# Later schedule for the second image's mean and variance, with the scalar engine's squaring order at the batch boundary

A Trainium2 kernel in raw Bass, reviewed for correctness before it was run.

## The reference

~~~python
import numpy as np
import jax
import jax.numpy as jnp
def _softmax(x, axis=-1):
    return jax.nn.softmax(x, axis=axis)
def _gelu(x):
    return jax.nn.gelu(x, approximate=True)
def _silu(x):
    return jax.nn.silu(x)
def _sigmoid(x):
    return jax.nn.sigmoid(x)
def _layernorm(x, axis=-1, eps=1e-05):
    m = jnp.mean(x, axis=axis, keepdims=True)
    v = jnp.var(x, axis=axis, keepdims=True)
    return (x - m) / jnp.sqrt(v + eps)
def _scatter_add(tgt, idx, src, axis=0):
    return tgt.at[idx].add(src)
def _segment_sum(src, seg, n):
    return jax.ops.segment_sum(src, seg, n)
kernel_name = 'mk_conv_preact_d1_conv_nhwc384_r2_3da043'
def setup_inputs(seed: int=0):
    np.random.seed(seed)
    _w = jnp.asarray
    def _rec_inputs():
        import jax
        import jax.numpy as jnp
        _gk = jax.random.key(seed)
        x = 0.0001064 + 1 * jax.random.normal(jax.random.fold_in(_gk, 1), (2, 128, 128, 192), jnp.float32)
        return x
    x = _rec_inputs()
    def _L0_conv_setup():
        import jax, jax.numpy as jnp
        import numpy as np
        WINDOW = (1, 5, 20)
        FILL = 1.0
        def box_sum(x, axis, w):
            if w == 1:
                return x
            lo = w // 2
            hi = w - lo - 1
            xm = jnp.moveaxis(x, axis, -1)
            shp = xm.shape
            xr = xm.reshape(-1, 1, shp[-1])
            k = jnp.ones((1, 1, w), x.dtype)
            y = jax.lax.conv_general_dilated(xr, k, window_strides=(1,), padding=[(lo, hi)])
            return jnp.moveaxis(y.reshape(shp), -1, axis)
        key = jax.random.key(seed)
        x = jax.random.normal(key, (2, 128, 128, 192), dtype=jnp.float32)
        return {'x': x}
    _L0_conv_all = _L0_conv_setup()
    _L0_conv_in = {k: v for k, v in _L0_conv_all.items() if k in ()}
    del _L0_conv_all
    return {'x': x}
def reference(x):
    import jax
    import jax.numpy as jnp
    def _L0_conv_ref(x):
        import jax, jax.numpy as jnp
        import numpy as np
        WINDOW = (1, 5, 20)
        FILL = 1.0
        def box_sum(x, axis, w):
            if w == 1:
                return x
            lo = w // 2
            hi = w - lo - 1
            xm = jnp.moveaxis(x, axis, -1)
            shp = xm.shape
            xr = xm.reshape(-1, 1, shp[-1])
            k = jnp.ones((1, 1, w), x.dtype)
            y = jax.lax.conv_general_dilated(xr, k, window_strides=(1,), padding=[(lo, hi)])
            return jnp.moveaxis(y.reshape(shp), -1, axis)
        w0, w1, w2 = WINDOW
        s = box_sum(box_sum(x, 1, w0), 2, w1)
        num = box_sum(s * s, 3, w2)
        d = box_sum(box_sum(box_sum(x * x, 1, w0), 2, w1), 3, w2)
        c0 = box_sum(jnp.ones((x.shape[1],), x.dtype), 0, w0)
        c1 = box_sum(jnp.ones((x.shape[2],), x.dtype), 0, w1)
        norm = c0[:, None] * c1[None, :]
        denum = d * norm[None, :, :, None]
        return jnp.nan_to_num(num / denum, nan=FILL)
    def _gn(v, G=32, eps=1e-05):
        B_, H_, W_, C_ = v.shape
        g = v.reshape(B_, H_, W_, G, C_ // G)
        m = jnp.mean(g, axis=(1, 2, 4), keepdims=True)
        s = jnp.var(g, axis=(1, 2, 4), keepdims=True)
        return ((g - m) / jnp.sqrt(s + eps)).reshape(v.shape)
    def _ln_c(v, eps=1e-06):
        m = jnp.mean(v, axis=-1, keepdims=True)
        s = jnp.var(v, axis=-1, keepdims=True)
        return (v - m) / jnp.sqrt(s + eps)
    def _ln_t(v, eps=1e-05):
        m = jnp.mean(v, axis=-1, keepdims=True)
        s = jnp.var(v, axis=-1, keepdims=True)
        return (v - m) / jnp.sqrt(s + eps)
    def _to_tokens(v):
        B_, H_, W_, C_ = v.shape
        return v.reshape(B_, H_ * W_, C_)
    def _from_tokens(t, like):
        return t.reshape(like.shape)
    x = x + _L0_conv_ref(_gn(x))
    return x
_drawn_inputs = setup_inputs
def setup_inputs(seed=0):
    import zlib
    import numpy as np
    out = dict(_drawn_inputs(seed))
    spreads = {}
    factors = {}
    for name, (base, spread) in spreads.items():
        noise = np.random.default_rng([zlib.crc32(name.encode()), seed]).standard_normal(out[name].shape)
        drawn = base * np.exp(spread * noise) if base else spread * noise
        out[name] = jnp.asarray(drawn.astype(out[name].dtype))
    for name, factor in factors.items():
        out[name] = (out[name] * factor).astype(out[name].dtype)
    return out
~~~

## The kernel before

This version passed the check below.

~~~python
from contextlib import ExitStack
import concourse.bass as bass
from concourse import mybir
F32 = mybir.dt.float32
ALU = mybir.AluOpType
ACT = mybir.ActivationFunctionType
AX = mybir.AxisListType
BATCH, ROWS, W, C = 2, 128, 128, 192
GROUPS = 32
GC = C // GROUPS
W_WIN, C_WIN = 5, 20
W_LO = W_WIN // 2
C_LO = C_WIN // 2
C_HI = C_WIN - C_LO - 1
EPS = 1e-5
TINY = 1e-26
CA = 128
CB = C - CA
NA = CA + C_LO
B0 = CA - C_HI - 1
NB = C - B0
PAIR = 2
STEP = 8
PPS = STEP // PAIR
STEPS = ROWS // STEP
TOTAL = BATCH * STEPS
PAIRS = STEPS * PPS
PCOLS = PAIR * C
TILES = PCOLS // 128
QUAD = 2
RING = 4
AHEAD = ((3,), (4,), (5,), (6,)), ((), (4,), (5,), (6, 7))
NONE = ((), (), (), ())
RAW = 10
SLOTS = RAW + STEPS
HOME = (RAW, 0)
LOADS = 8
LOAD_STEPS = STEPS // LOADS
SUMMED = PPS - 1
PADDED = C_LO + C + C_HI
SUM_STEPS = 2
KEEP_WARM = 32
BLOCK = 32
BLOCKS = ROWS // BLOCK
SPB = BLOCK // STEP
LATE_SETS = ((0, 3), (1, 2))
TRIPLES = (2 * BLOCKS, 2 * len(LATE_SETS))
COUNT = tuple(ROWS * GC // n for n in TRIPLES)
ACT_GROUPS = 8
DVE_GROUPS = GROUPS - ACT_GROUPS
ACT_COUNT = ROWS * GC
FROM = (7, 10)
REST = 12
LEFT = [(0, g) for g in range(PPS * (REST - FROM[0]), DVE_GROUPS)] \
    + [(1, g) for g in range(PPS * (REST - FROM[1]), DVE_GROUPS)]
MEASURED = REST + -(-len(LEFT) // (2 * PPS))
ACT_FROM = 10
ACT_SUMS = 4
ACT_STEPS = 2 * ACT_GROUPS // ACT_SUMS
POOL_FROM, POOL_TO = 10, 14
MEAN_AT, SQUARES_AT, VAR_AT = (STEPS - 2, 3), (STEPS - 1, 0), (STEPS - 1, 1)
TK=2
def static(v):
    return isinstance(v, int)
def wait_count(eng, sem, count):
    if not static(count) or count > 0:
        eng.wait_ge(sem, count)
def window_ratio_kernel(nc, x, out):
    ctx = ExitStack()
    with ctx:
        sb = lambda name, shape: ctx.enter_context(nc.sbuf_tensor(name, shape, F32))
        ps = lambda name: ctx.enter_context(nc.psum_tensor(name, [128, 512], F32))
        sem = lambda name: ctx.enter_context(nc.semaphore(name))
        xs = sb("xs", [128, SLOTS * STEP, C])
        xc = sb("xc", [128, RING, PCOLS])
        xc2 = sb("xc2", [128, RING, PCOLS])
        s2 = [sb(f"s2_{i}", [128, PCOLS]) for i in range(2)]
        u = [sb(f"u_{i}", [128, PCOLS]) for i in range(2)]
        q = [sb(f"q_{i}", [128, PCOLS]) for i in range(2)]
        t1 = sb("t1", [128, PPS, PCOLS])
        t2 = sb("t2", [128, QUAD, PCOLS])
        b5 = sb("b5", [128, W])
        b5d = sb("b5d", [128, W])
        b20a = sb("b20a", [128, NA])
        b20b = sb("b20b", [128, PAIR, NB])
        b20a_r = [sb(f"b20a_r{b}", [128, NA]) for b in range(BATCH)]
        b20b_r = [sb(f"b20b_r{b}", [128, PAIR, NB]) for b in range(BATCH)]
        mean_c = [sb(f"mean_c{b}", [128, C]) for b in range(BATCH)]
        averager = [sb(f"averager{b}", [128, 128]) for b in range(BATCH)]
        c1_row = sb("c1_row", [128, W])
        c1_mean = sb("c1_mean", [128, PCOLS])
        tiny_bias = sb("tiny_bias", [128, 1])
        wins = sb("wins", [128, 2, PAIR, PADDED])
        padded = wins[:, 0, :, :]
        win_a = wins[:, 1, :, :]
        unused = wins[:, :, :, :].rearrange("p i r c -> p (i r c)")[:, 0:ACT_COUNT]\
            .rearrange("p (r c) -> p r c", c=GC)
        act_sums = sb("act_sums", [128, 2, ACT_GROUPS])
        act_m2 = sb("act_m2", [128, ACT_GROUPS])
        win_b = sb("win_b", [128, PAIR, PADDED])
        inv_var_g = sb("inv_var_g", [128, GROUPS])
        inv_var_c = sb("inv_var_c", [128, C])
        triples = [sb(f"triples{b}", [128, GROUPS, TRIPLES[b], 3]) for b in range(BATCH)]
        dev = sb("dev", [128, GROUPS, TRIPLES[0]])
        mean_sum = sb("mean_sum", [128, GROUPS])
        dev_sum = sb("dev_sum", [128, GROUPS])
        m2_sum = sb("m2_sum", [128, GROUPS])
        ssq_c = sb("ssq_c", [128, C])
        inv_var = sb("inv_var", [128, 2])
        S = [ps("S0"), ps("S1")]
        U = [ps("U0"), ps("U1")]
        D = [ps("D0"), ps("D1")]
        N = [ps("N0"), ps("N1")]
        mean_ps = D[1][:, PCOLS:PCOLS + GROUPS]
        var_ps = D[1][:, PCOLS + GROUPS:PCOLS + GROUPS + 2]
        var_g_ps = D[1][:, PCOLS + GROUPS + 2:PCOLS + 2 * GROUPS + 2]
        c1_mean_ps = N[1][:, 0:PCOLS]
        loaded0 = [sem(f"loaded0_{j}") for j in range(LOADS)]
        loaded1 = [sem(f"loaded1_{j}") for j in range(len(LATE_SETS))]
        raw_kept = sem("raw_kept")
        c1_mean_in_psum = sem("c1_mean_in_psum")
        c1_mean_ready = sem("c1_mean_ready")
        raw_centred = sem("raw_centred")
        consts_ready = sem("consts_ready")
        pool_own = sem("pool_own")
        dve_own = sem("dve_own")
        mean_sum_ready = sem("mean_sum_ready")
        mean_in_psum = sem("mean_in_psum")
        ssq_ready = sem("ssq_ready")
        var_in_psum = sem("var_in_psum")
        mean_ready = sem("mean_ready")
        b20_ready = sem("b20_ready")
        inv_var_c_ready = sem("inv_var_c_ready")
        scaled = sem("scaled")
        win2_ready = sem("win2_ready")
        win4_ready = sem("win4_ready")
        win_step = sem("win_step")
        summed_ready = sem("summed_ready")
        xc_ready = sem("xc_ready")
        xc2_ready = sem("xc2_ready")
        s_ready = sem("s_ready")
        u_ready = sem("u_ready")
        s2_ready = sem("s2_ready")
        us_ready = sem("us_ready")
        d_ready = sem("d_ready")
        n_ready = sem("n_ready")
        r0_ready = sem("r0_ready")
        q_ready = sem("q_ready")
        measured = sem("measured")
        act_measured = sem("act_measured")
        t1_ready = sem("t1_ready")
        t2_ready = sem("t2_ready")
        ratio_ready = sem("ratio_ready")
        out_ready = sem("out_ready")
        stored = [sem("stored0"), sem("stored1")]
        block = ctx.enter_context(nc.Block())
        def is_summed(t, k, b):
            return b == 1 and k == SUMMED and not (static(t) and t == TOTAL - 1)
        def u_count(t, k, b):
            if b == 0:
                return PPS * t + k + 1
            return PAIRS + (PPS - 1) * (t - STEPS) + k + 1 - (k == SUMMED and is_summed(t, k, b))
        def u_count_before(t, k, back, b):
            return u_count(t - (k < back), (k - back) % PPS, b)
        def x_rows(n, b, pairs=1):
            return xs[:, bass.ds((n - b * PAIRS) * PAIR + HOME[b] * STEP, pairs * PAIR), :]
        def dram_rows(t, b, n, pairs):
            return t[b, bass.ds((n - b * PAIRS) * PAIR, pairs * PAIR), :, :].rearrange("h w c -> w h c")
        def raw_box(n, pairs=1):
            flat = xs[:, 0:RAW * STEP, :].rearrange("p r c -> p (r c)")
            return flat[:, bass.ds(n * PCOLS, pairs * PCOLS)]
        def centre(eng, ops, n, k, b):
            wait_count(eng, s_ready, n - RING + 1)
            wait_count(eng, xc2_ready, n - RING + 1)
            for c0, c1 in ((0, CA), (CA, C)):
                to = xc[:, k % RING, PAIR * c0:PAIR * c1].rearrange("p (r c) -> p r c", r=PAIR)
                mean = mean_c[b][:, c0:c1].unsqueeze(1).to_broadcast([128, PAIR, c1 - c0])
                last = ops.tensor_tensor(to, x_rows(n, b)[:, :, c0:c1], mean, ALU.subtract)
            last.then_inc(xc_ready, 1)
        @block.sync
        def _(sp):
            for j in range(LOADS):
                sp.dma_start(x_rows(j * LOAD_STEPS * PPS, 0, LOAD_STEPS * PPS),
                             dram_rows(x, 0, j * LOAD_STEPS * PPS, LOAD_STEPS * PPS)).then_inc(loaded0[j], 16)
            def store(t, b, parity):
                sp.wait_ge(out_ready, (PPS // QUAD) * (t + 1))
                sp.dma_start(dram_rows(out, b, t * PPS, PPS), x_rows(PPS * t, b, PPS)).then_inc(stored[parity], 16)
            def load1(t):
                arrived = next(loaded1[j] for j, blocks in enumerate(LATE_SETS) if t // SPB in blocks)
                sp.dma_start(x_rows(PAIRS + PPS * t, 1, PPS), dram_rows(x, 1, PAIRS + PPS * t, PPS)).then_inc(arrived, 16)
            for t in range(STEPS):
                if t < RAW:
                    sp.wait_ge(s2_ready, PPS * (t + 1))
                    load1(t)
                if 0 < t <= STEPS - RAW:
                    sp.wait_ge(stored[(t - 1) % 2], 16 * ((t - 1) // 2 + 1))
                    load1(RAW + t - 1)
                store(t, 0, t % 2)
            with sp.Fori(STEPS // 2, STEPS - 1) as i:
                store(2 * i, 1, 0)
                store(2 * i + 1, 1, 1)
            store(TOTAL - 2, 1, 0)
            for k in range(PPS):
                n = PPS * (TOTAL - 1) + k
                sp.wait_ge(out_ready, (PPS // QUAD) * (TOTAL - 1) + k + 1)
                sp.dma_start(dram_rows(out, 1, n, 1), x_rows(n, 1)).then_inc(stored[1], 16)
            sp.wait_ge(stored[0], 16 * TOTAL // 2)
            sp.wait_ge(stored[1], 16 * (TOTAL // 2 - 1 + PPS))
        def wait_loaded1(eng, j):
            eng.wait_ge(loaded1[j], 16 * SPB * len(LATE_SETS[j]))
        @block.gpsimd
        def _(pool):
            own = [0]
            def band(ap, conditions):
                nc.gpsimd.memset(ap, 1.0).then_inc(pool_own, 1)
                own[0] += 1
                for base, channel, pattern in conditions:
                    pool.wait_ge(pool_own, own[0])
                    nc.gpsimd.affine_select(out=ap, in_=ap, compare_op=ALU.is_ge, fill=0.0, base=base,
                                            pattern=pattern, channel_multiplier=channel)\
                      .then_inc(pool_own, 1)
                    own[0] += 1
            band(b5[:, :], [(W_LO, -1, [[1, W]]), (W_LO, 1, [[-1, W]])])
            band(b20a[:, :], [(C_HI, -1, [[1, NA]]), (C_LO, 1, [[-1, NA]])])
            band(b20b[:, :, :], [
                (B0 - CA + C_HI, -1, [[CB, PAIR], [1, NB]]), (CA - B0 + C_LO, 1, [[-CB, PAIR], [-1, NB]]),
                (0, 1, [[-CB, PAIR], [0, NB]]), (CB - 1, -1, [[CB, PAIR], [0, NB]])])
            pool.wait_ge(pool_own, own[0])
            nc.gpsimd.memset(averager[1][:, :], 1.0 / (TRIPLES[1] * 128))
            nc.gpsimd.memset(averager[0][:, :], 1.0 / (TRIPLES[0] * 128)).then_inc(consts_ready, 1)
            def centre_raw(n):
                box = raw_box(n, QUAD).rearrange("p (n w) -> p n w", n=QUAD)
                nc.gpsimd.tensor_tensor(box, box, c1_mean[:, :].unsqueeze(1).to_broadcast([128, QUAD, PCOLS]),
                                        ALU.subtract).then_inc(raw_centred, 1)
            def sum_fours(t):
                i = t - STEPS + 1
                pool.wait_ge(xc2_ready, PPS * t + SUMMED + 1)
                pool.wait_ge(inv_var_c_ready, 1)
                for c0, c1 in ((0, CA), (CA, C)):
                    source = xc2[:, SUMMED, PAIR * c0:PAIR * c1].rearrange("p (r c) -> p r c", r=PAIR)
                    last = nc.gpsimd.tensor_tensor(
                        padded[:, :, C_LO + c0:C_LO + c1], source,
                        inv_var_c[:, c0:c1].unsqueeze(1).to_broadcast([128, PAIR, c1 - c0]), ALU.mult)
                last.then_inc(scaled, 1)
                pool.wait_ge(scaled, i)
                n = C + 18
                nc.gpsimd.tensor_tensor(win_a[:, :, 0:n], padded[:, :, 0:n], padded[:, :, 1:n + 1], ALU.add)\
                  .then_inc(win2_ready, 1)
                pool.wait_ge(win2_ready, i)
                n = C + 16
                nc.gpsimd.tensor_tensor(win_b[:, :, 0:n], win_a[:, :, 0:n], win_a[:, :, 2:n + 2], ALU.add)\
                  .then_inc(win4_ready, 1)
            def step(t, b, raw=False, squaring=False):
                for k in range(0, PPS, QUAD):
                    if raw:
                        centre_raw(PPS * t + k)
                    for m in range(k + QUAD, k + 2 * QUAD):
                        if b and m == PPS + 1:
                            sum_fours(t)
                        centre(pool, nc.gpsimd, PPS * t + m, m, b)
                        if squaring:
                            n = PPS * t + m
                            pool.wait_ge(xc_ready, n + 1)
                            pool.wait_ge(xc2_ready, n)
                            pool.wait_ge(u_ready, n - RING + 1)
                            part = m % RING
                            nc.gpsimd.tensor_tensor(xc2[:, part, :], xc[:, part, :], xc[:, part, :], ALU.mult)\
                              .then_inc(xc2_ready, 1)
            for j in range(LOADS):
                pool.wait_ge(loaded0[j], 16)
            pool.wait_ge(raw_kept, PPS * RAW)
            pool.wait_ge(mean_ready, 1)
            for n in range(QUAD):
                centre(pool, nc.gpsimd, n, n, 0)
            pool.wait_ge(c1_mean_ready, 1)
            step(0, 0, True)
            with pool.Fori(1, RAW) as t:
                step(t, 0, True)
            with pool.Fori(POOL_FROM, POOL_TO) as t:
                step(t, 0, squaring=True)
            with pool.Fori(POOL_TO, STEPS - 1) as t:
                step(t, 0)
            for n in (PAIRS - 2, PAIRS - 1):
                centre(pool, nc.gpsimd, n, n, 0)
            for j in range(len(LATE_SETS)):
                wait_loaded1(pool, j)
            pool.wait_ge(act_measured, 2 * ACT_GROUPS)
            nc.gpsimd.memset(padded[:, :, :], 0.0).then_inc(pool_own, 1)
            pool.wait_ge(pool_own, own[0] + 1)
            pool.wait_ge(mean_ready, 2)
            for n in (PAIRS, PAIRS + 1):
                centre(pool, nc.gpsimd, n, n, 1)
            with pool.Fori(STEPS, TOTAL - 1) as t:
                step(t, 1)
            for n in (2 * PAIRS - 2, 2 * PAIRS - 1):
                centre(pool, nc.gpsimd, n, n, 1)
        @block.scalar
        def _(act):
            def square_xc(t, buf):
                act.wait_ge(xc_ready, t + 1)
                wait_count(act, u_ready, PPS * (t - 1))
                nc.scalar.activation(xc2[buf][:, :, :], xc[buf][:, :, :], ACT.Square).then_inc(xc2_ready, 1)
            def square_s(t, k, raw):
                n = PPS * t + k
                if raw:
                    act.wait_ge(raw_centred, (PPS // QUAD) * t + k // QUAD + 1)
                    source = raw_box(n)
                else:
                    act.wait_ge(s_ready, n + 1)
                    source = S[k % 2][:, 0:PCOLS]
                wait_count(act, n_ready, n - 1)
                nc.scalar.activation(s2[k % 2][:, :], source, ACT.Square).then_inc(s2_ready, 1)
            def keep_u(t, k, b):
                n = PPS * t + k
                act.wait_ge(u_ready, u_count(t, k, b))
                wait_count(act, d_ready, n - 1)
                nc.scalar.activation(u[k % 2][:, :], U[k % 2][:, 0:PCOLS], ACT.Copy).then_inc(us_ready, 1)
            def take_root(n, k):
                act.wait_ge(d_ready, n + 1)
                wait_count(act, t2_ready, n - 1)
                nc.scalar.activation(q[k % 2][:, :], D[k % 2][:, 0:PCOLS], ACT.Abs_reciprocal_sqrt,
                                     bias=tiny_bias[:, 0:1]).then_inc(r0_ready, 1)
            def square_root(n, k):
                act.wait_ge(r0_ready, n + 1)
                nc.scalar.activation(q[k % 2][:, :], q[k % 2][:, :], ACT.Square).then_inc(q_ready, 1)
            def square_xc(t, k, b):
                n = PPS * t + k
                if static(t) and (t, k) == (POOL_TO, 2):
                    act.wait_ge(xc2_ready, n)
                act.wait_ge(xc_ready, n + 1)
                if b and k == SUMMED:
                    act.wait_ge(d_ready, n - RING + 1)
                else:
                    wait_count(act, u_ready, u_count(t - 1, k, b))
                nc.scalar.activation(xc2[:, k % RING, :], xc[:, k % RING, :], ACT.Square).then_inc(xc2_ready, 1)
            def measure(kind, i):
                first = HOME[1] * STEP
                g = DVE_GROUPS + i
                nc.scalar.activation(unused, xs[:, first:first + ROWS, bass.ds(g * GC, GC)],
                                     (ACT.Identity, ACT.Square)[kind], scale=-1.0, bias=xs[:, first, bass.ds(g * GC, 1)],
                                     accum_out=act_sums[:, kind, bass.ds(i, 1)])\
                  .then_inc(act_measured, 1)
            def step(t, b, raw=False, to_raw=False, last=False, ahead=None, measuring=None):
                def measure_of_step(j):
                    i = ACT_SUMS * (t - ACT_FROM) + j
                    if False:
                        act.wait_ge(act_measured, i)
                    measure(measuring, i - measuring * ACT_GROUPS)
                b_next = 1 if static(t) and t == STEPS - 1 else b
                for k in range(PPS):
                    n = PPS * t + k
                    end = k == PPS - 1
                    if not (last and end):
                        square_s(t + end, (k + 1) % PPS, to_raw if end else raw)
                        if not is_summed(t, k + 1, b):
                            keep_u(t + end, (k + 1) % PPS, b_next if end else b)
                    take_root(n, k)
                    for m in (ahead or AHEAD[b])[k]:
                        square_xc(t + m // PPS, m % PPS, b_next if m >= PPS else b)
                    square_root(n, k)
                    if measuring is not None:
                        measure_of_step(k)
            act.wait_ge(consts_ready, 2)
            nc.scalar.activation(q[0][:, 0:1], tiny_bias[:, 0:1], ACT.Abs_reciprocal_sqrt)
            for n in range(PPS * RAW):
                act.wait_ge(s_ready, n + 1)
                nc.scalar.activation(raw_box(n), S[n % 2][:, 0:PCOLS], ACT.Copy).then_inc(raw_kept, 1)
            square_xc(0, 0, 0)
            act.wait_ge(c1_mean_in_psum, 1)
            nc.scalar.activation(c1_mean[:, :], c1_mean_ps, ACT.Copy).then_inc(c1_mean_ready, 1)
            square_xc(0, 1, 0)
            keep_u(0, 0, 0)
            square_s(0, 0, True)
            step(0, 0, True, True, ahead=((2, 3), (4,), (5,), (6,)))
            with act.Fori(1, RAW - 1) as t:
                step(t, 0, True, True)
            step(RAW - 1, 0, True, False, ahead=((3,), (4,), (5,), ()))
            for j in range(len(LATE_SETS)):
                wait_loaded1(act, j)
            with act.Fori(ACT_FROM, ACT_FROM + ACT_STEPS // 2) as t:
                step(t, 0, ahead=NONE, measuring=0)
            with act.Fori(ACT_FROM + ACT_STEPS // 2, POOL_TO - 1) as t:
                step(t, 0, ahead=NONE, measuring=1)
            step(POOL_TO - 1, 0, ahead=((), (), (), (6,)), measuring=1)
            for t in range(POOL_TO, STEPS):
                step(t, 0)
            step(STEPS, 1, ahead=((3,), (4,), (5,), (6, 7)))
            with act.Fori(STEPS + 1, TOTAL - 1) as t:
                step(t, 1)
            step(TOTAL - 1, 1, last=True, ahead=NONE)
        @block.tensor
        def _(pe):
            def box5(bank, data, k, weights):
                for j in range(TILES):
                    tile = data[:, k % RING, 128 * j:128 * (j + 1)]
                    mm = nc.tensor.matmul(bank[k % 2][:, 128 * j:128 * (j + 1)], tile, weights[:, :],
                                          start=True, stop=True)
                return mm
            def box5_raw(n):
                for r in range(PAIR):
                    row, half = (HOME[0] * STEP) + PAIR * n + r, slice(CB * r, CB * (r + 1))
                    nc.tensor.matmul(S[n % 2][:, 128 * r:128 * (r + 1)], xs[:, row, 0:CA], b5[:, :],
                                     start=True, stop=True)
                    mm = nc.tensor.matmul(S[n % 2][half, 128 * PAIR:PCOLS], xs[:, row, CA:C], b5[:, :],
                                          start=True, stop=True)
                return mm
            def first_stage(t, k, b, raw=False):
                n = PPS * t + k
                if not raw:
                    pe.wait_ge(xc_ready, n + 1)
                    wait_count(pe, s2_ready, n - 1)
                    box5(S, xc, k, b5).then_inc(s_ready, 1)
                if is_summed(t, k, b):
                    return
                pe.wait_ge(xc2_ready, n + 1)
                wait_count(pe, us_ready, u_count_before(t, k, 2, b))
                box5(U, xc2, k, b5d).then_inc(u_ready, 1)
            def box20(bank, data, b):
                o = bank[:, 0:PCOLS].rearrange("p (r c) -> p r c", r=PAIR)
                nc.tensor.matmul(o[:, 0, 0:NA], data[:, 0:128], b20a_r[b][:, :], start=True, stop=False,
                                 skip_group_check=True)
                nc.tensor.matmul(o[:, 1, 0:NA], data[:, 128:256], b20a_r[b][:, :], start=False, stop=False,
                                 skip_group_check=True)
                return nc.tensor.matmul(o[:, :, B0:C], data[:, 256:384], b20b_r[b][:, :, :], start=False, stop=True,
                                        skip_group_check=True)
            def second_stage(t, k, b, extra=None):
                n = PPS * t + k
                wait_count(pe, t1_ready, n - 1)
                if is_summed(t, k, b):
                    pe.wait_ge(summed_ready, t - STEPS + 1)
                    mm = nc.tensor.matmul(D[k % 2][:, 0:PCOLS], b5d[:, :], xc2[:, k, :], start=True, stop=True)
                else:
                    pe.wait_ge(us_ready, u_count(t, k, b))
                    mm = box20(D[k % 2], u[k % 2], b)
                if extra is not None:
                    mm = extra()
                mm.then_inc(d_ready, 1)
                pe.wait_ge(s2_ready, n + 1)
                wait_count(pe, t2_ready, n - 1)
                box20(N[k % 2], s2[k % 2], b).then_inc(n_ready, 1)
            def average_means(b):
                pe.wait_ge(mean_sum_ready, b + 1)
                return nc.tensor.matmul(mean_ps, averager[b][:, :], mean_sum[:, :], start=True, stop=True)
            def average_squares(b):
                pe.wait_ge(ssq_ready, b + 1)
                if b:
                    nc.tensor.matmul(var_g_ps, averager[0][:, :], ssq_c[:, 0:C:GC], start=True, stop=True)
                column = averager[0][:, 0:1]
                nc.tensor.matmul(var_ps[:, 0:1], ssq_c[:, 0:CA], column, start=True, stop=True)
                for r in range(PAIR):
                    mm = nc.tensor.matmul(var_ps[CB * r:CB * (r + 1), 1:2], ssq_c[:, CA:C], column,
                                          start=True, stop=True)
                return mm
            def spread_c1_mean():
                for r in range(PAIR):
                    cols, half = slice(128 * r, 128 * (r + 1)), slice(CB * r, CB * (r + 1))
                    nc.tensor.matmul(c1_mean_ps[:, cols], mean_c[0][0:1, 0:CA], c1_row[0:1, :],
                                     start=True, stop=True)
                    mm = nc.tensor.matmul(c1_mean_ps[half, 128 * PAIR:PCOLS], mean_c[0][0:1, CA:C], c1_row[0:1, :],
                                          start=True, stop=True)
                return mm
            def step(t, b, raw=False, to_raw=False, last=False, begun=False, extras=None):
                b_next = 1 if static(t) and t == STEPS - 1 else b
                for k in range(PPS):
                    end = k == PPS - 1
                    if not (last and end or begun and k == 0):
                        first_stage(t + end, (k + 1) % PPS, b_next if end else b, to_raw if end else raw)
                    second_stage(t, k, b, extras.get((t, k)) if extras else None)
            pe.wait_ge(consts_ready, 2)
            for n in range(PPS * RAW):
                if n % (PPS * LOAD_STEPS) == 0:
                    pe.wait_ge(loaded0[n // (PPS * LOAD_STEPS)], 16)
                wait_count(pe, raw_kept, n - 1)
                box5_raw(n).then_inc(s_ready, 1)
            for _ in range(KEEP_WARM):
                nc.tensor.matmul(N[0][:, 0:W], b5[:, :], b5[:, :], start=True, stop=True)
            average_means(0).then_inc(mean_in_psum, 1)
            pe.wait_ge(mean_ready, 1)
            spread_c1_mean().then_inc(c1_mean_in_psum, 1)
            first_stage(0, 0, 0, True)
            average_squares(0).then_inc(var_in_psum, 1)
            first_stage(0, 1, 0, True)
            pe.wait_ge(c1_mean_ready, 1)
            pe.wait_ge(b20_ready, 1)
            step(0, 0, True, True, begun=True)
            with pe.Fori(1, RAW - 1) as t:
                step(t, 0, True, True)
            pe.wait_ge(raw_kept, PPS * RAW)
            step(RAW - 1, 0, True, False)
            with pe.Fori(RAW, MEAN_AT[0]) as t:
                step(t, 0)
            for t in range(MEAN_AT[0], STEPS):
                step(t, 0, extras={MEAN_AT: lambda: average_means(1), VAR_AT: lambda: average_squares(1)})
            pe.wait_ge(b20_ready, 2)
            with pe.Fori(STEPS, TOTAL - 1) as t:
                step(t, 1)
            step(TOTAL - 1, 1, last=True)
        @block.vector
        def _(dve):
            own = [0]
            def link(ins):
                own[0] += 1
                ins.then_inc(dve_own, 1)
                dve.wait_ge(dve_own, own[0])
            def measure(b, j, g0, count):
                for g in range(count):
                    home = HOME[b] * STEP
                    rows = xs[:, home:home + ROWS, bass.ds((g0 + g) * GC, GC)]\
                        .rearrange("p (a r) c -> p a r c", r=BLOCK)
                    if b:
                        first, second = LATE_SETS[j]
                        rows = rows[:, first:second + 1:second - first, :, :]
                    else:
                        rows = rows[:, j, :, :]
                    to = triples[b][:, bass.ds(g0 + g, 1), 2 * j:2 * j + 2, :]
                    last = nc.vector.bn_stats(to.rearrange("p g a b -> p (g a b)"), rows)
                return last
            def sum_triples(b):
                nc.vector.tensor_reduce(mean_sum[:, :], triples[b][:, :, :, 1], AX.X, ALU.add)\
                  .then_inc(mean_sum_ready, 1)
                nc.vector.tensor_reduce(m2_sum[:, :], triples[b][:, :, :, 2], AX.X, ALU.add)
            def spread_mean(b):
                mean_g = mean_ps.unsqueeze(2)
                nc.vector.tensor_copy(mean_c[b][:, :].rearrange("p (g c) -> p g c", g=GROUPS),
                                      mean_g.to_broadcast([128, GROUPS, GC])).then_inc(mean_ready, 1)
                link(nc.vector.tensor_tensor(dev[:, :, 0:TRIPLES[b]], triples[b][:, :, :, 1],
                                             mean_g.to_broadcast([128, GROUPS, TRIPLES[b]]), ALU.subtract))
            def sum_squares(b):
                d = dev[:, :, 0:TRIPLES[b]]
                by_channel = lambda a: a[:, :].unsqueeze(2).to_broadcast([128, GROUPS, GC])
                link(nc.vector.tensor_tensor(d, d, d, ALU.mult))
                link(nc.vector.tensor_reduce(dev_sum[:, :], d, AX.X, ALU.add))
                nc.vector.scalar_tensor_tensor(ssq_c[:, :].rearrange("p (g c) -> p g c", g=GROUPS),
                                               by_channel(dev_sum), float(COUNT[b]), by_channel(m2_sum),
                                               ALU.mult, ALU.add).then_inc(ssq_ready, 1)
            def fold_variance(b):
                link(nc.vector.tensor_scalar(inv_var[:, :], var_ps, 1.0 / COUNT[0], EPS, ALU.mult, ALU.add))
                link(nc.vector.reciprocal(inv_var[:, :], inv_var[:, :]))
                nc.vector.tensor_scalar(b20a_r[b][:, :], b20a[:, :], inv_var[:, 0:1], None, ALU.mult)
                nc.vector.tensor_scalar(b20b_r[b][:, :, :], b20b[:, :, :], inv_var[:, 1:2], None, ALU.mult)\
                  .then_inc(b20_ready, 1)
            def spread_inverse():
                link(nc.vector.tensor_scalar(inv_var_g[:, :], var_g_ps, 1.0 / COUNT[0], EPS, ALU.mult, ALU.add))
                link(nc.vector.reciprocal(inv_var_g[:, :], inv_var_g[:, :]))
                nc.vector.tensor_copy(inv_var_c[:, :].rearrange("p (g c) -> p g c", g=GROUPS),
                                      inv_var_g[:, :].unsqueeze(2).to_broadcast([128, GROUPS, GC]))\
                  .then_inc(inv_var_c_ready, 1)
            def sum_windows(t):
                done = SUM_STEPS * (t - STEPS)
                boxed = xc2[:, SUMMED, :].rearrange("p (r c) -> p r c", r=PAIR)
                dve.wait_ge(win4_ready, t - STEPS + 1)
                for i, (to, source, shift, n) in enumerate(((win_a, win_b, 4, C + 8), (boxed, win_a, 8, C))):
                    nc.vector.tensor_tensor(to[:, :, 0:n], source[:, :, 0:n], source[:, :, shift:shift + n],
                                            ALU.add).then_inc(win_step, 1)
                    dve.wait_ge(win_step, done + i + 1)
                nc.vector.tensor_tensor(boxed, boxed, win_b[:, :, 16:16 + C], ALU.add).then_inc(summed_ready, 1)
            def quotient(n, k):
                dve.wait_ge(q_ready, n + 1)
                nc.vector.scalar_tensor_tensor(t1[:, k, :], D[k % 2][:, 0:PCOLS], -TINY, q[k % 2][:, :],
                                               ALU.add, ALU.mult).then_inc(t1_ready, 1)
                dve.wait_ge(n_ready, n + 1)
                nc.vector.scalar_tensor_tensor(t2[:, k % QUAD, :], N[k % 2][:, 0:PCOLS], TINY, q[k % 2][:, :],
                                               ALU.add, ALU.mult).then_inc(t2_ready, 1)
            def finish(n, k, b, pairs, count):
                flat = lambda a: a.rearrange("p a b -> p (a b)")
                ratio = flat(t1[:, k:k + pairs, :])
                rows = flat(x_rows(n, b, pairs))
                dve.wait_ge(t2_ready, n + pairs)
                nc.vector.scalar_tensor_tensor(ratio, ratio, 2.0, flat(t2[:, k % QUAD:k % QUAD + pairs, :]),
                                               ALU.add, ALU.mult).then_inc(ratio_ready, 1)
                dve.wait_ge(ratio_ready, count)
                nc.vector.scalar_tensor_tensor(rows, ratio, 1.0, rows, ALU.min, ALU.add).then_inc(out_ready, 1)
            def step(t, b, before=None, after=None, last=False):
                for k in range(PPS):
                    n = PPS * t + k
                    if before and (t, k) in before:
                        before[t, k]()
                    if k == 1 and is_summed(t, SUMMED, b):
                        sum_windows(t)
                    quotient(n, k)
                    if after:
                        after(k)
                    if last:
                        finish(n, k, b, 1, (PPS // QUAD) * t + k + 1)
                    elif k % QUAD == QUAD - 1:
                        finish(n + 1 - QUAD, k + 1 - QUAD, b, QUAD, (PPS // QUAD) * t + k // QUAD + 1)
            nc.vector.memset(tiny_bias[:, :], -TINY)
            link(nc.vector.memset(c1_row[:, :], float(W_WIN)))
            for e in range(W_LO):
                for w in (e, W - 1 - e):
                    last = nc.vector.memset(c1_row[:, w:w + 1], float(W_LO + 1 + e))
            link(last)
            dve.wait_ge(consts_ready, 1)
            nc.vector.scalar_tensor_tensor(b5d[:, :], b5[:, :], -1.0, c1_row[:, :], ALU.mult, ALU.mult)\
              .then_inc(consts_ready, 1)
            for j in range(BLOCKS):
                for load in range(j * LOADS // BLOCKS, (j + 1) * LOADS // BLOCKS):
                    dve.wait_ge(loaded0[load], 16)
                last = measure(0, j, 0, GROUPS)
            link(last)
            sum_triples(0)
            dve.wait_ge(mean_in_psum, 1)
            spread_mean(0)
            sum_squares(0)
            dve.wait_ge(var_in_psum, 1)
            fold_variance(0)
            def measure1(j, g):
                measure(1, j, g, 1).then_inc(measured, 1)
            def take_act_sums():
                dve.wait_ge(act_measured, 2 * ACT_GROUPS)
                to = triples[1][:, DVE_GROUPS:GROUPS, :, :]
                by_triple = lambda a: a.unsqueeze(2).to_broadcast([128, ACT_GROUPS, TRIPLES[1]])
                total, squares = act_sums[:, 0, :], act_sums[:, 1, :]
                shift = xs[:, HOME[1] * STEP, DVE_GROUPS * GC:C:GC]
                link(nc.vector.tensor_tensor(act_m2[:, :], total, total, ALU.mult))
                nc.vector.scalar_tensor_tensor(to[:, :, :, 1], by_triple(total), -1.0 / ACT_COUNT, by_triple(shift),
                                               ALU.mult, ALU.add)
                link(nc.vector.scalar_tensor_tensor(act_m2[:, :], act_m2[:, :], -1.0 / ACT_COUNT, squares,
                                                    ALU.mult, ALU.add))
                link(nc.vector.tensor_scalar(to[:, :, :, 2], by_triple(act_m2[:, :]), 1.0 / TRIPLES[1], None,
                                             ALU.mult))
            with dve.Fori(0, FROM[0]) as t:
                step(t, 0)
            wait_loaded1(dve, 0)
            with dve.Fori(FROM[0], FROM[1]) as t:
                step(t, 0, after=lambda k: measure1(0, PPS * (t - FROM[0]) + k))
            wait_loaded1(dve, 1)
            with dve.Fori(FROM[1], REST) as t:
                step(t, 0, after=lambda k: (measure1(0, PPS * (t - FROM[0]) + k),
                                            measure1(1, PPS * (t - FROM[1]) + k)))
            def take_mean():
                dve.wait_ge(r0_ready, PPS * MEAN_AT[0] + MEAN_AT[1] + 1)
                spread_mean(1)
            def take_variance():
                dve.wait_ge(r0_ready, PPS * VAR_AT[0] + VAR_AT[1] + 1)
                fold_variance(1)
                spread_inverse()
            def take_sums():
                take_act_sums()
                dve.wait_ge(measured, len(LATE_SETS) * DVE_GROUPS)
                sum_triples(1)
            for t in range(REST, STEPS):
                pairs = [LEFT[2 * p:2 * p + 2] for p in range(PPS * (t - REST), PPS * (t - REST + 1))]
                step(t, 0, before={(STEPS - 2, TK): take_sums, MEAN_AT: take_mean,
                                   SQUARES_AT: lambda: sum_squares(1), VAR_AT: take_variance},
                     after=lambda k: [measure1(j, g) for j, g in pairs[k]])
            with dve.Fori(STEPS, TOTAL - 1) as t:
                step(t, 1)
            step(TOTAL - 1, 1, last=True)
def kernel(x):
    import numpy as np
    import concourse.bacc as bacc
    from concourse.bass_utils import run_bass_kernel_spmd
    nc = bacc.Bacc("TRN2", target_bir_lowering=False, num_devices=1)
    x = np.ascontiguousarray(x)
    x_dram = nc.dram_tensor("x", x.shape, F32, kind="ExternalInput").ap()
    out_dram = nc.dram_tensor("out", x.shape, F32, kind="ExternalOutput").ap()
    window_ratio_kernel(nc, x_dram, out_dram)
    r = run_bass_kernel_spmd(nc, [{"x": x}], core_ids=[0])
    return r.results[0]["out"]
~~~

## The change

The kernel overlaps the second image's group statistics with the last steps of the first image. This version moves that chain later: the sums are taken at (14, 3), the mean at (15, 1), the squares at (15, 2) and the variance at (15, 3). The scalar engine's squarings of the first batch-1 pairs move to the end of step 15. The engine then does not wait in the middle of the step for centred pairs that need the new mean.

~~~diff
--- before.py
+++ after.py
@@ -57,10 +57,10 @@
 ACT_FROM = 10
 ACT_SUMS = 4
 ACT_STEPS = 2 * ACT_GROUPS // ACT_SUMS
 POOL_FROM, POOL_TO = 10, 14
-MEAN_AT, SQUARES_AT, VAR_AT = (STEPS - 2, 3), (STEPS - 1, 0), (STEPS - 1, 1)
-TK=2
+MEAN_AT, SQUARES_AT, VAR_AT = (STEPS - 1, 1), (STEPS - 1, 2), (STEPS - 1, 3)
+TK=(14,3)
 def static(v):
     return isinstance(v, int)
 def wait_count(eng, sem, count):
     if not static(count) or count > 0:
@@ -381,10 +381,10 @@
                 step(t, 0, ahead=NONE, measuring=0)
             with act.Fori(ACT_FROM + ACT_STEPS // 2, POOL_TO - 1) as t:
                 step(t, 0, ahead=NONE, measuring=1)
             step(POOL_TO - 1, 0, ahead=((), (), (), (6,)), measuring=1)
-            for t in range(POOL_TO, STEPS):
-                step(t, 0)
+            step(STEPS - 2, 0)
+            step(STEPS - 1, 0, ahead=((3,),(),(),(4,5,6)))
             step(STEPS, 1, ahead=((3,), (4,), (5,), (6, 7)))
             with act.Fori(STEPS + 1, TOTAL - 1) as t:
                 step(t, 1)
             step(TOTAL - 1, 1, last=True, ahead=NONE)
@@ -640,9 +640,9 @@
                 dve.wait_ge(measured, len(LATE_SETS) * DVE_GROUPS)
                 sum_triples(1)
             for t in range(REST, STEPS):
                 pairs = [LEFT[2 * p:2 * p + 2] for p in range(PPS * (t - REST), PPS * (t - REST + 1))]
-                step(t, 0, before={(STEPS - 2, TK): take_sums, MEAN_AT: take_mean,
+                step(t, 0, before={TK: take_sums, MEAN_AT: take_mean,
                                    SQUARES_AT: lambda: sum_squares(1), VAR_AT: take_variance},
                      after=lambda k: [measure1(j, g) for j, g in pairs[k]])
             with dve.Fori(STEPS, TOTAL - 1) as t:
                 step(t, 1)
~~~

## The check

The check is the build for the chip, then a run in the instruction-level simulator with its race detector on. The run must end, and the outputs must be finite and agree with the reference within bounds. The ways it can end:

A. it passes
B. a data race: two accesses to the same memory (SBUF, PSUM or DRAM) that nothing orders, a PSUM bank conflict among them
C. a semaphore race: a wait that different increments can meet, or an increment or clear that is not ordered with a wait and can change what the wait sees
D. deadlock or hang: instructions wait on each other for ever, whether the build finds the cycle, the simulator stops, or the run times out
E. NaN or inf turns up in an output or on the way
F. wrong values: finite, but they differ from the reference by more than the check allows
G. a read of memory that was never written or still holds another tile's data, or an access out of bounds
H. the build refuses the kernel: no space, an operand or instruction that the hardware rules do not allow, or a check of the builder such as low-precision accumulation
I. the chip stops the program with an error

## The review, before the run

**Slots of the statistics.** `mean_ps` and `var_ps` lie in `D[1]`, so their extras must ride on an odd k. (15, 1) and (15, 3) both do.

- The mean is written before the `d_ready` increment of pair 61. DVE reads it after `r0_ready` ≥ 62, when ACT's read of that bank is over.
- PE rewrites `D[1]` for pair 63 only after `wait_count(pe, t1_ready, n - 1)`, that is 62. DVE reaches that count after `spread_mean(1)`, whose reads come earlier in its queue and whose last read is linked. Safe.
- `sum_squares(1)` runs before `quotient(62)` and waits for nothing in pair 62. PE's `ssq_ready` ≥ 2 at (15, 3) can therefore be met.
- `take_variance` waits for `r0_ready` ≥ 64, then reads `var_ps` before `quotient(63)`. The next writer of `D[1]`, pair 65, needs `t1_ready` ≥ 64. Safe.

**Sums.** `LEFT` has 4 + 16 = 20 entries, two per pair, so the last `measure1` is at (14, 1). `TK=(14,3)` comes after it, and `measured` reaches 48. ACT's 16 measurements end at step 13.

**Pool.** The first batch-1 centring waits for `mean_ready` ≥ 2, now set at (15, 1). Pairs 62 and 63 are centred before that wait, so pair 61's work does not depend on it. No cycle there.

**xc2 count.** Each pair gets one increment, in order:
- ACT squares 0 to 41.
- Pool squares 42 to 57.
- ACT squares 58 at step 13, then 59 to 62 at step 14.
- ACT squares 63 at (15, 0).
- Pairs 64, 65 and 66 now come only in the k = 3 slot of step 15.

`xc2_ready` is therefore 64 when ACT enters k = 3.

**Least trusted place: `ahead=((3,),(),(),(4,5,6))`.** Inside ACT's `step`, each k runs `square_s`, `keep_u` and `take_root`, and only then `for m in (ahead or AHEAD[b])[k]: square_xc(...)`. At t = 15, k = 3, `end` is true, so the order is:

1. `square_s(16, 0)` waits for `s_ready` ≥ 65. PE can supply this once Pool has centred pair 64.
2. `keep_u(16, 0, 1)` waits for `u_ready` ≥ `u_count(16, 0, 1)` = 64 + 0 + 0 + 1 = 65. The guard `is_summed(t, k + 1, b)` has b = 0 here, so the call is not skipped.
3. `take_root(63, 3)`.
4. `square_xc(16, 0)`, which is m = 4 and would raise `xc2_ready` to 65.

The only source of the 65th `u_ready` is PE's `first_stage(16, 0)`. After the S box it executes `pe.wait_ge(xc2_ready, n + 1)` with n = 64, so it needs 65. Pool no longer squares at this point, so only item 4 can give that increment. ACT's queue is in order, and item 4 stands behind item 2.

ACT waits for PE's U box and PE waits for ACT's square. The old order did m = 4 at k = 1, two slots before `keep_u(16, 0)`.

The other engines cannot break the cycle:
- DVE stops in `take_variance` at `r0_ready` ≥ 64, since `take_root(63)` is item 3.
- Pool stops at centring pair 68, which needs `s_ready` and `xc2_ready` ≥ 65. `s_ready` reaches 65, `xc2_ready` stays at 64.
- SP waits for `out_ready` of step 15's last half.

This is the unsatisfiable set of semaphore waits that the Trainium skill's page "Debugging Trainium Hangs" lists first among causes. It does not depend on timing.

**Others.** Shapes, dtypes, operand placement and arithmetic are untouched, so the build rules and numerics stay as in the passing version. No new unordered access appears before the stop. Batch 1's `AHEAD[1]` keeps m = 4 at k = 1, so later steps would be sound if they were reached.

Chances: A 2%, B 1%, C 1%, D 94%, E 0.5%, F 0.5%, G 0.5%, H 0.3%, I 0.2%.

Forecast: D

## The result

The version deadlocked.

~~~text
DeadlockException: Deadlock detected!
simulate(): machine quiescent with 16 timeline(s) still parked — deadlock:
  core 0 I-123: parked on SemWait { wait: SyncWait { sync_type: semaphore, id: 144, ant_name: Some("out_ready"), wait_mode: sem_ge_imm, wait_value: Some(32), wait_reg: None }, receive_overhead_ns: 0 }
  core 0 I-1305: parked on SemWait { wait: SyncWait { sync_type: semaphore, id: 132, ant_name: Some("u_ready"), wait_mode: sem_ge_imm, wait_value: Some(65), wait_reg: None }, receive_overhead_ns: 4 }
  core 0 I-2165: parked on SemWait { wait: SyncWait { sync_type: semaphore, id: 130, ant_name: Some("xc2_ready"), wait_mode: sem_ge_imm, wait_value: Some(65), wait_reg: None }, receive_overhead_ns: 12 }
  core 0 I-3074: parked on SemWait { wait: SyncWait { sync_type: semaphore, id: 137, ant_name: Some("r0_ready"), wait_mode: sem_ge_imm, wait_value: Some(64), wait_reg: None }, receive_overhead_ns: 7 }
  core 0 I-3076: parked on DeviceAcquire { device: Engine { engine: DVE, component: WAIT_STAGE }, role: OTHER, parts: DeviceParts { mask: 65535, mode: 0 } }
  core 0 I-3078: parked on DeviceAcquire { device: Engine { engine: DVE, component: WAIT_STAGE }, role: OTHER, parts: DeviceParts { mask: 65535, mode: 0 } }
  core 0 I-3079: parked on DeviceAcquire { device: Engine { engine: DVE, component: WAIT_STAGE }, role: OTHER, parts: DeviceParts { mask: 65535, mode: 0 } }
  core 0 I-3080: parked on DeviceAcquire { device: Engine { engine: DVE, component: WAIT_STAGE }, role: OTHER, parts: DeviceParts { mask: 65535, mode: 0 } }
  core 0 I-3082: parked on DeviceAcquire { device: Engine { engine: DVE, component: WAIT_STAGE }, role: OTHER, parts: DeviceParts { mask: 65535, mode: 0 } }
  core 0 I-3084: parked on DeviceAcquire { device: Engine { engine: DVE, component: WAIT_STAGE }, role: OTHER, parts: DeviceParts { mask: 65535, mode: 0 } }
  core 0 I-3086: parked on DeviceAcquire { device: Engine { engine: DVE, component: WAIT_STAGE }, role: OTHER, parts: DeviceParts { mask: 65535, mode: 0 } }
  core 0 I-3088: parked on DeviceAcquire { device: Engine { engine: DVE, component: WAIT_STAGE }, role: OTHER, parts: DeviceParts { mask: 65535, mode: 0 } }
  core 0 I-3254: parked on SemWait { wait: SyncWait { sync_type: semaphore, id: 130, ant_name: Some("xc2_ready"), wait_mode: sem_ge_reg, wait_value: None, wait_reg: Some("Pool_tmp_574") }, receive_overhead_ns: 8 }
  Core 0: PE waits for ACT, ACT waits for PE.
  The program has branches, so an instruction said to be still to come may never run.
  Core 0:
~~~

## The repair

A later version passed the same check. Against the failing version:

~~~diff
--- before.py
+++ after.py
@@ -59,7 +59,7 @@
 ACT_STEPS = 2 * ACT_GROUPS // ACT_SUMS
 POOL_FROM, POOL_TO = 10, 14
 MEAN_AT, SQUARES_AT, VAR_AT = (STEPS - 1, 1), (STEPS - 1, 2), (STEPS - 1, 3)
-TK=(14,3)
+TK=(15,0)
 def static(v):
     return isinstance(v, int)
 def wait_count(eng, sem, count):
@@ -383,7 +383,7 @@
                 step(t, 0, ahead=NONE, measuring=1)
             step(POOL_TO - 1, 0, ahead=((), (), (), (6,)), measuring=1)
             step(STEPS - 2, 0)
-            step(STEPS - 1, 0, ahead=((3,),(),(),(4,5,6)))
+            step(STEPS - 1, 0, ahead=((3,),(),(4,),(5,6)))
             step(STEPS, 1, ahead=((3,), (4,), (5,), (6, 7)))
             with act.Fori(STEPS + 1, TOTAL - 1) as t:
                 step(t, 1)
~~~

## Which parts matter

Each of these was run through the same check:

- only the part of the repair at lines 62 to 62 (from `TK=(14,3)`) of the failing version: deadlocked, as before
- only the part of the repair at lines 386 to 386 (from `step(STEPS - 1, 0, ahead=((3,),(),(),(4,5,6)))`) of the failing version: passed the check

## Why

**The fault.** It is the line `step(STEPS - 1, 0, ahead=((3,),(),(),(4,5,6)))`. It moves the scalar engine's squaring of the first batch-1 pair (pair 64, m = 4) from k = 1 to k = 3 of step 15. In that slot it stands behind a wait that needs its result.

**Code order on the two engines.** At t = 15, k = 3, `end` is true, and ACT's `step` issues in this order:

1. `square_s(16, 0)`.
2. `keep_u(16, 0, 1)`, which runs `act.wait_ge(u_ready, u_count(t, k, b))`. The count is 64 + 0 + 0 + 1 = 65.
3. `take_root(63, 3)`, which would raise `r0_ready` to 64.
4. `square_xc(16, 0, 1)`, which would raise `xc2_ready` to 65.

In its own k = 3 slot, PE issues `first_stage(16, 0)` and only then `second_stage(15, 3)`. The first stage boxes S and raises `s_ready` to 65. It then runs `pe.wait_ge(xc2_ready, n + 1)` with n = 64, which is 65, and only after it `box5(U, xc2, k, b5d).then_inc(u_ready, 1)`.

**Who waits for whom.** `xc2_ready` rises once per pair. ACT has squared 0 to 41, Pool 42 to 57, and ACT 58 to 63, so the count is 64. Pool squares only in its loop from `POOL_FROM` to `POOL_TO`. The 65th increment can therefore come only from ACT's item 4, behind item 2. The 65th `u_ready` can come only from PE's U box, behind its wait for that increment.

**Match with the tool.**
- One instruction is parked on `u_ready` 65 and one on `xc2_ready` 65, and the tool says "PE waits for ACT, ACT waits for PE."
- `square_xc(17, 0)` in step 16 also waits for `u_ready` 65. The wait on `r0_ready` 64 rules it out, because it shows that item 3 has not run.
- That wait is DVE's `take_variance` at (15, 3). The `WAIT_STAGE` lines name the same engine, DVE.
- SP needs `out_ready` 32, and DVE has issued the finish that makes it 31.
- Pool's wait on `xc2_ready` uses a register whose value is not printed. By the code it fits the centring of pair 68, which needs 65.

**The repair.** The cure is `ahead=((3,),(),(4,),(5,6))`. Pair 64 is now squared at k = 2, after `take_root(62, 2)` and before `keep_u(16, 0, 1)`. PE can then pass 65, raise `u_ready` and release ACT.

The earlier waits of that square can be met. Its `u_ready` count is 62. Its `xc_ready` 65 needs Pool's centring after the mean taken at (15, 1), which waits for `r0_ready` 62, from ACT's k = 1. This removes the cycle and does not merely silence the check.

Pairs 65 and 66 may stay at k = 3, because `keep_u(16, 1, 1)` comes at k = 0 of step 16.

**What has no part in it.** `TK=(15,0)` alone deadlocked as before, and the `ahead` line alone passed. `TK` only decides when DVE takes the sums. The later `MEAN_AT`, `SQUARES_AT` and `VAR_AT` stand unchanged in the passing version, so they do not cause the hang by themselves.

**Not settled.** Whether the later statistics slots pass with the old ACT order, m = 4 at k = 1, was not run. The runs also do not show whether the new schedule is faster.

## On a chip

It would do harm: the two engines' in-order waits need each other's later increment whatever the timing, so the kernel would never finish. The Trainium skill's page "Debugging Trainium Hangs" lists an unsatisfiable set of semaphore waits as a cause of hangs and says that an execute which outlives its timeout is reported as `NRT_TIMEOUT` or status 1204. This rests on the code and that page; no chip run is shown.

## The review in hindsight

The review was right, and named both the cycle and the letter. The deciding step was to write out ACT's k = 3 slot in issue order and number it: `keep_u(16, 0, 1)` is item 2 and `square_xc(16, 0)` is item 4.

Two counts closed it. `u_count(16, 0, 1)` is 65, and the tally of every `xc2_ready` producer gave 64 on entry to that slot, with Pool no longer squaring. The review also saw that the guard `is_summed(t, k + 1, b)` is evaluated with b = 0, so `keep_u` is not skipped.

Its account of the bystanders matches the message: DVE at `r0_ready` 64, SP short of the last half of step 15, Pool on `xc2_ready`. It cleared the `TK` slot, and the part runs agree.

No real flaw shows. It could have stated the rule that gives the repair at once: with these slots, the square of relative pair m must be issued at k no later than m - 2. As far as this cycle goes, that allows k = 2 for m = 4 and k = 3 for m = 5.

## What to carry to other kernels

When work is moved later in an in-order engine's queue, list every wait that the queue issues between its old place and its new one, those earlier in the new slot included. Check whether any of those waits needs, through another engine, the increment that the moved work gives.
In a software pipeline that looks one pair ahead, an engine that produces pair n must issue that work before the first wait in its own queue on anything derived from pair n, and the last slot of a step already touches the next step.
Tally every producer of the semaphore up to that slot, across all engines, and compare the count with the wait value.
